# A change to a kernel

A Trainium2 kernel in raw Bass. Each change is traced through the code before it is run; then its result is given, and at the end why.

## The inputs

The reference program's inputs, by name, type and shape:

~~~text
x: float32 [32, 64, 256]
ctx_1024: float32 [32, 1601, 256]
L0_xattn_Wq: float32 [256, 256]
L0_xattn_bq: float32 [256]
L0_xattn_Wk: float32 [256, 256]
L0_xattn_bk: float32 [256]
L0_xattn_Wv: float32 [256, 256]
L0_xattn_bv: float32 [256]
L0_xattn_gamma: float32 [256]
L0_xattn_beta: float32 [256]
L0_attn_w_kv: float32 [256, 512]
L0_attn_w_q: float32 [128, 256]
L0_attn_b_q: float32 [128]
L0_attn_w_out: float32 [256, 256]
L0_attn_b_out: float32 [256]
L0_ffn_router_w: float32 [16, 256]
L0_ffn_router_bias: float32 [16]
L0_ffn_up_proj: float32 [16, 256, 128]
L0_ffn_gate_proj: float32 [16, 256, 128]
L0_ffn_down_proj: float32 [16, 128, 256]
L0_ffn_sh_gate: float32 [256, 256]
L0_ffn_sh_up: float32 [256, 256]
L0_ffn_sh_down: float32 [256, 256]
~~~

## The kernel

This version passes the check below. Parts that the changes do not touch are left out, as marked.

~~~python
from contextlib import ExitStack
import concourse.bass as bass
from concourse import mybir
def perceiver_layer(nc, t, out):
    fp32 = mybir.dt.float32
    i32 = mybir.dt.int32
    u32 = mybir.dt.uint32
    ALU = mybir.AluOpType
    ACT = mybir.ActivationFunctionType
    AX = mybir.AxisListType
    x_in, ctx_in = t["x"], t["ctx_1024"]
    NL, NB, D = x_in.shape
    KEYS = ctx_in.shape[1]
    P = 128
    DH = D // P
    TOK = NL * NB
    PAIRS = TOK // P
    KT = KEYS // P
# ... lines 19 to 25 left out
    KG = 4
    EARLY = 5
    KPARTS = [range(lo, min(lo + KG, KT + 1)) for lo in range(0, KT + 1, KG)]
# ... lines 29 to 38 left out
    CHUNKS = (4, 5, 5, 2)
# ... lines 40 to 50 left out
    with cross:
# ... lines 52 to 55 left out
        banks = cross.enter_context(nc.psum_tensor("banks", [P, 8 * 512], fp32))
        bank = [banks[:, 512 * n:512 * n + 512] for n in range(8)]
# ... lines 58 to 186 left out
        S = bank[0:QUADS]
        T = bank[4:6]
        U = bank[6]
# ... lines 190 to 211 left out
        qT_copied = sem("qT_copied")
# ... lines 213 to 223 left out
        probT_done = sem("probT_done")
        probT_copied = sem("probT_copied")
        pv_done = sem("pv_done")
        rowsum_ready = sem("rowsum_ready")
        rinv_ready = sem("rinv_ready")
        Un_ready = sem("Un_ready")
# ... lines 230 to 242 left out
        masks_ready = sem("masks_ready")
        w_qp_ready = sem("w_qp_ready")
        prep_done = sem("prep_done")
        prep_copied = sem("prep_copied")
        smalls_ready = sem("smalls_ready")
        zeroed = sem("zeroed")
        x1b_ready = sem("x1b_ready")
        xnT2_done = sem("xnT2_done")
        xnT2_copied = sem("xnT2_copied")
        vrep_done = sem("vrep_done")
        v_blk_ready = sem("v_blk_ready")
        qN_done = sem("qN_done")
        qN_copied = sem("qN_copied")
        n2T_copied = sem("n2T_copied")
        q2_done = sem("q2_done")
        q2_copied = sem("q2_copied")
        k2_done = sem("k2_done")
        k2_copied = sem("k2_copied")
        k_blk_ready = sem("k_blk_ready")
        s2_done = sem("s2_done")
        head_max_ready = sem("head_max_ready")
        shifted_ready = sem("shifted_ready")
        exp2_done = sem("exp2_done")
        head_sum_ready = sem("head_sum_ready")
        head_inv_ready = sem("head_inv_ready")
        attnT_done = sem("attnT_done")
        attnT_copied = sem("attnT_copied")
        pv2_done = sem("pv2_done")
        o_copied = sem("o_copied")
        oT_done = sem("oT_done")
        oT_copied = sem("oT_copied")
        proj_done = sem("proj_done")
        x2_ready = sem("x2_ready")
        stat2_ready = sem("stat2_ready")
        mv2_ready = sem("mv2_ready")
        var2_ready = sem("var2_ready")
        rstd2_ready = sem("rstd2_ready")
        n2_ready = sem("n2_ready")
        n2a_ready = sem("n2a_ready")
        n2b_ready = sem("n2b_ready")
        experts_loaded = sem("experts_loaded")
        blank_ready = sem("blank_ready")
        blanked = sem("blanked")
        n2T_done = sem("n2T_done")
        logitsT_done = sem("logitsT_done")
        logitsT_copied = sem("logitsT_copied")
        logits_done = sem("logits_done")
        logits_ready = sem("logits_ready")
        best_ready = sem("best_ready")
        best_at_ready = sem("best_at_ready")
        chosen_ready = sem("chosen_ready")
        before_done = sem("before_done")
        gap_ready = sem("gap_ready")
        gap_exp = sem("gap_exp")
        mix_ready = sem("mix_ready")
        tiles_step = sem("tiles_step")
        place_step = sem("place_step")
        place_ready = sem("place_ready")
        expert_step = sem("expert_step")
        dest_ready = sem("dest_ready")
        scattered = sem("scattered")
        shared_up_done = sem("shared_up_done")
        shared_silu = sem("shared_silu")
        shared_hid_ready = sem("shared_hid_ready")
        shared_done = sem("shared_done")
        shared_added = sem("shared_added")
        rowT_done = sem("rowT_done")
        rowT_copied = sem("rowT_copied")
        dest_copied = sem("dest_copied")
        gu_done = sem("gu_done")
        silu_done = sem("silu_done")
        hid_ready = sem("hid_ready")
        hidT_done = sem("hidT_done")
        hidT_copied = sem("hidT_copied")
        down_done = sem("down_done")
        y_ready = sem("y_ready")
        mixed_ready = sem("mixed_ready")
        written = sem("written")
        kv_loaded = [sem(f"kv_loaded{r}") for r in range(KV_RING)]
        row_loaded = [sem(f"row_loaded{r}") for r in range(ROWS)]
# ... lines 323 to 329 stand in the diff
        def columns(c):
            return (c % DH) * P + (c // DH) * Q
        @block.sync
        def _(sp):
            rows = x_in.rearrange("l b c -> (l b) c").rearrange("(i p) c -> p i c", p=P)
            for to, of in ((wq, "L0_xattn_Wq"), (wk, "L0_xattn_Wk")):
                sp.dma_start(to[:, :, :], t[of].rearrange("(k p) f -> p k f", p=P)).then_inc(qk_loaded, 16)
            def load_x(n):
                sp.dma_start(x_all[:, 4 * n:4 * n + 4, :], rows[:, 4 * n:4 * n + 4, :]).then_inc(x_loaded[n], 16)
            def load_part(i, r, g):
                pair = ctx_in[bass.ds(2 * i, 2)]
                ks = KPARTS[g]
                if ks[0] < KT:
                    sp.dma_start(ring[:, r, :, ks[0]:ks[-1] + 1, :].rearrange("p b k c -> p b (k c)"),
                                 pair[:, 0:KT * P, :].rearrange("b (p k) c -> p b k c", k=KT)[:, :, ks[0]:ks[-1] + 1, :]
                                 .rearrange("p b k c -> p b (k c)")).then_inc(ctx_loaded[r], 16)
                else:
                    sp.dma_start(ring[0:TAIL, r, :, KT, :],
                                 pair[:, KT * P:KEYS, :].rearrange("b p c -> p b c")).then_inc(ctx_loaded[r], 16)
            def load(i, r):
                for g in range(len(KPARTS)):
                    load_part(i, r, g)
            def load_q(i, r):
                for a in range(QUADS):
                    sp.dma_start(q_rep[Q * a:Q * a + Q, r, :, :].rearrange("p c s -> p (c s)"), q_of(i)).then_inc(q_loaded[r], 16)
            def store(k):
                sp.wait_ge(n1_ready, k + 1)
                cols = mid.rearrange("(s l) c -> l s c", l=NL)
                for b in range(2):
                    sp.dma_start(cols[bass.ds(2 * k + b, 1)].squeeze(0),
                                 stage[64 * b:64 * b + 64, :, :].rearrange("p a c -> p (a c)")).then_inc(stored, 16)
            sp.sem_inc(stored, 32)
            def store_q(n):
                m = STAGED[n]
                sp.wait_ge(qT_copied, 2 * n + 2)
                to = q_dram[4 * n:4 * n + 4].rearrange("i j (a x) -> j i a x", a=QUADS)
                for a in range(QUADS):
                    sp.dma_start(to[:, :, a, :], q_stage[m][Q * a:Q * a + Q].rearrange("j i d s -> j i (d s)"))\
                        .then_inc(q_stored[m], 16)
            load_x(0)
            load_x(1)
            sp.wait_ge(tails_ready, RING)
            load(0, 0)
            load_x(2)
            load_x(3)
            load(1, 1)
            sp.wait_ge(wT_done, 2)
            load(2, 2)
            sp.dma_start(wv[:, :, :], t["L0_xattn_Wv"].rearrange("(k p) f -> p k f", p=P)).then_inc(rest_loaded, 16)
            for to, of in ((bv_b, "L0_xattn_bv"), (gamma_b, "L0_xattn_gamma"), (beta_b, "L0_xattn_beta")):
                sp.dma_start(to[:, :], t[of].partition_broadcast(P)).then_inc(rest_loaded, 16)
            sp.dma_start(bq2_col[:, :], t["L0_attn_b_q"].rearrange("(p a) -> p a", a=1)).then_inc(rest_loaded, 16)
            sp.dma_start(bout_b[:, :], t["L0_attn_b_out"].partition_broadcast(P)).then_inc(rest_loaded, 16)
            sp.dma_start(rbias_b[:, :], t["L0_ffn_router_bias"].partition_broadcast(P)).then_inc(rest_loaded, 16)
            store_q(2)
            store_q(3)
            def follow(i, r, stores=True):
                sp.wait_ge(block_used, (i - RING + 1) * BLOCKS)
                load_q(i, r)
                if stores:
                    store(i - RING - 2)
                for g in range(len(KPARTS)):
                    sp.wait_ge(pv_done, (i - RING) * len(KPARTS) + (g + 1))
                    load_part(i, r, g)
            follow(RING, 0, stores=False)
            sp.wait_ge(q_stored[1], 16 * QUADS)
            sp.wait_ge(q_stored[0], 4 * 16 * QUADS)
            follow(RING + 1, 1, stores=False)
            for i in range(RING + 2, RING + 4):
                follow(i, i % RING)
            with sp.Fori(0, (PAIRS - RING - 4) // RING) as it:
                for u in range(RING):
                    follow(it * RING + (RING + 4 + u), (RING + 4 + u) % RING)
            store(PAIRS - RING - 2)
            store(PAIRS - RING - 1)
            sp.wait_ge(pv_done, (PAIRS - 2) * len(KPARTS))
            for to, of in zip(raw_weights, ("attn_w_out", "ffn_sh_gate", "ffn_sh_up", "ffn_sh_down")):
                sp.dma_start(to, t["L0_" + of].rearrange("(k p) c -> p k c", p=P)).then_inc(prep_loaded, 16)
            sp.dma_start(w_q, t["L0_attn_w_q"]).then_inc(prep_loaded, 16)
            for q in range(GB):
# ... lines 410 to 460 left out
            for n, size in enumerate(CHUNKS):
                first = sum(CHUNKS[:n])
                for k in range(TOPK):
                    sp.dma_start(y_all[k][:, first:first + size, :],
                                 y_dram[k * TOK:(k + 1) * TOK, :].rearrange("(g p) c -> p g c", p=P)[:, first:first + size, :])\
                        .then_inc(y_loaded[n], 16)
            for n, size in enumerate(CHUNKS):
                first = sum(CHUNKS[:n])
                sp.wait_ge(mixed_ready, TOPK * (first + size))
                for q in range(GB):
                    sp.dma_start(out.rearrange("l (g q) c -> q l g c", q=GB)[q][:, first:first + size, :],
                                 x2_all[NL * q:NL * q + NL, first:first + size, :]).then_inc(written, 16)
# ... lines 473 to 595 left out
        def _(act):
# ... lines 597 to 606 left out
            def rows_turned(n):
                for dh in range(DH):
                    act.wait_ge(xnT_done, n + 1)
                    act.copy(xnT[:, n % 2, dh, :], T[dh][:, :]).then_inc(xnT_copied, 1)
            def query_blocks(n):
# ... lines 612 to 614 left out
                for dc in range(DH):
                    act.wait_ge(qT_done, 2 * n + dc + 1)
                    act.activation(q_stage[m][:, :, dc, :], bank[6 + dc][:, :].rearrange("p (i s) -> p i s", i=4),
                                   ACT.Identity, bias=bqk_col[:, dc:dc + 1]).then_inc(qT_copied, 1)
            def store_q(n, lo, hi):
                m = STAGED[n]
                act.wait_ge(qT_copied, 2 * n + 2)
# ... lines 622 to 645 left out
            def turned_out(i):
                for g, ks in enumerate(KPARTS):
                    rows = P if ks[0] < KT else TAIL
                    act.wait_ge(probT_done, i * len(KPARTS) + (g + 1))
                    act.copy(probT[0:rows, ks[0]:ks[-1] + 1, :].rearrange("p a b -> p (a b)"),
                             PT_BANKS[g][0:rows, 0:len(ks) * P]).then_inc(probT_copied, 1)
# ... lines 652 to 736 left out
                if ahead:
                    act.wait_ge(rowT_done, s + 1)
                    act.copy(rowT[:, p].rearrange("p a b -> p (a b)"), bank[p][:, 0:D]).then_inc(rowT_copied, 1)
                if back1:
                    act.wait_ge(gu_done, s)
                    act.activation(silu_g[:, 1 - p, :], bank[3 - p][:, 0:HID], ACT.Silu).then_inc(silu_done, 1)
            def hidden_out(k, p):
                act.wait_ge(hidT_done, k + 1)
                act.copy(hidT[:, p, :], bank[4 + p][:, 0:P]).then_inc(hidT_copied, 1)
            turn(0, 0, back1=False)
            turn(1, 1)
            with act.Fori(1, SLOTS // 2) as it:
                for p in range(2):
                    turn(it * 2 + p, p)
                    hidden_out(it * 2 + (p - 2), p)
            for s in range(SLOTS // 2 * 2, SLOTS + 2):
                turn(s, s % 2, s < SLOTS, s < SLOTS + 1)
                hidden_out(s - 2, s % 2)
        @block.tensor
        def _(pe):
            pe.wait_ge(const_step, 5)
            pe.wait_ge(qk_loaded, 32)
            for of, to in ((wq, 0), (wk, 1)):
                for kd in range(DH):
                    for fc in range(DH):
                        last = pe.transpose(bank[to][:, fc * D + kd * P:fc * D + kd * P + P],
                                            of[:, kd, fc * P:fc * P + P], ident[:, :])
                last.then_inc(wT_done, 1)
            pe.wait_ge(wT_copied, 2)
            for kd in range(DH):
                for fc in range(DH):
                    last = pe.matmul(bank[2][:, kd * D:kd * D + D], wqT[:, fc, kd * P:kd * P + P], wkT[:, fc, :],
                                     start=fc == 0, stop=fc == DH - 1)
            last.then_inc(wqk_done, 1)
            def key_bias():
                pe.wait_ge(bk_rep_ready, 1)
                for fc in range(DH):
                    pe.matmul(bank[3][:, 0:D], bk_rep[:, fc, :], wqT[:, fc, :], start=fc == 0, stop=fc == DH - 1)
                for fc in range(DH):
                    last = pe.matmul(bank[3][:, D:D + 1], bk_rep[:, fc, :], bq_col[:, fc:fc + 1],
                                     start=fc == 0, stop=fc == DH - 1)
                last.then_inc(wqk_done, 1)
            def queries_turned(n):
                pe.wait_ge(xn_ready, 4 * n + 4)
                if n >= 1:
                    pe.wait_ge(xnT_copied, 2 * n)
                for dh in range(DH):
                    for a in range(4):
                        last = pe.transpose(T[dh][:, a * P:a * P + P], xn_all[:, 4 * n + a, dh * P:dh * P + P], ident[:, :])
                last.then_inc(xnT_done, 1)
            def queries_projected(n, dc):
                pe.wait_ge(xnT_copied, 2 * n + 2)
                if n >= 1:
                    pe.wait_ge(qT_copied, 2 * n - 1 + dc)
                for k in range(DH):
                    last = pe.matmul(bank[6 + dc][:, :], wqk[:, k, dc * P:dc * P + P], xnT[:, n % 2, k, :],
                                     start=k == 0, stop=k == DH - 1)
                last.then_inc(qT_done, 1)
            def queries_of(n):
                for dc in range(DH):
                    queries_projected(n, dc)
            queries_turned(0)
            pe.wait_ge(qkb_loaded, 32)
            for dc in range(DH):
                for fc in range(DH):
                    last = pe.matmul(bank[3][:, 300 + dc:301 + dc], wkT[:, fc, dc * P:dc * P + P], bq_col[:, fc:fc + 1],
                                     start=fc == 0, stop=fc == DH - 1)
            last.then_inc(wqk_done, 1)
            pe.wait_ge(wqk_copied, 2)
            queries_of(0)
            key_bias()
            queries_turned(1)
            queries_of(1)
            def scores(i, r, round_):
                pe.wait_ge(q_loaded[r], (round_ + 1) * 16 * QUADS)
                for c in range(BLOCKS):
                    pe.wait_ge(block_ready, i * BLOCKS + (c + 1))
                    for a in range(QUADS):
                        mine = slice(Q * a, Q * a + Q)
                        for b in range(2):
# ... lines 817 to 832 stand in the diff
                            last = pe.matmul(U[64 * b:64 * b + 64, 0:D], probT[0:rows, k, 64 * b:64 * b + 64],
                                             ring[0:rows, r, b, k, :], start=k == 0, stop=k == KT)
                    last.then_inc(pv_done, 1)
            def flip(i):
                pe.wait_ge(Un_ready, i + 1)
                for dh in range(DH):
                    last = pe.transpose(M[:, dh * P:dh * P + P], Un[:, dh * P:dh * P + P], ident[:, :])
                last.then_inc(UT_done, 1)
            def project(i):
                pe.wait_ge(UT_copied, i + 1)
                for k in range(DH):
                    last = pe.matmul(M[:, D:2 * D], UT[:, k, :], wv[:, k, :], start=k == 0, stop=k == DH - 1)
# ... lines 845 to 851 stand in the diff
                        pe.wait_ge(res_ready, i - 2)
                    flip(i - 2)
                if back1:
                    pe.wait_ge(Un_ready, i - 1)
                    weigh(i - 1, (r - 1) % RING)
                if back2:
                    project(i - 2)
                if ahead:
                    turn_probs(i)
            pe.wait_ge(bk_row_copied, 1)
            scores(0, 0, 0)
# ... lines 863 to 870 stand in the diff
            queries_of(3)
            pe.wait_ge(qT_copied, 4 * DH)
            weigh(0, 0)
            pe.wait_ge(xnT_copied, 4 * DH)
            turn_probs(1)
            pe.wait_ge(rest_loaded, 112)
            turn(2, 2, 0, back3=False)
            with pe.Fori(0, (PAIRS - RING) // RING) as it:
                for u in range(RING):
                    turn(it * RING + (RING + u), u, it + 1)
            turn(PAIRS - 1, (PAIRS - 1) % RING, (PAIRS - 1) // RING)
            turn(PAIRS, PAIRS % RING, None, ahead=False)
            turn(PAIRS + 1, (PAIRS + 1) % RING, None, ahead=False, back1=False)
            pe.wait_ge(prep_loaded, 16 * (GB + 6))
            pe.wait_ge(w_qp_ready, 1)
            for k in range(DH):
                pe.transpose(T[0][:, k * QD:k * QD + QD],
                             w_qp[:, k * P:k * P + P], ident[:, :])
                pe.transpose(T[0][:, 256 + k * NE:256 + k * NE + NE], router_w[:, k * P:k * P + P], ident[0:NE, 0:NE])
            pe.transpose(T[0][:, 300:300 + NP], w_kv4, ident[0:NP, 0:NP]).then_inc(prep_done, 1)
            for m, of in enumerate(raw_weights):
                for kd in range(DH):
                    for fc in range(DH):
                        last = pe.transpose(bank[m][:, fc * D + kd * P:fc * D + kd * P + P],
                                            of[:, kd, fc * P:fc * P + P], ident[:, :])
                last.then_inc(prep_done, 1)
            def rows_in(i, r, round_):
                pe.wait_ge(kv_loaded[r], round_ * 32 + 32)
                for dh in range(DH):
                    last = pe.transpose(bank[0][:, dh * P:dh * P + P], kv_in[:, r, dh * P:dh * P + P], ident[:, :])
                last.then_inc(xnT2_done, 1)
            def values(i, r):
                for b in range(GB):
                    mine = slice(NL * b, NL * b + NL)
                    last = pe.matmul(bank[1 + b][0:HG * NP, 0:D], w_rep[mine, :, :].rearrange("p h n -> p (h n)"),
                                     kv_in[mine, r, :], start=True, stop=True)
                last.then_inc(vrep_done, 1)
            def queries(i):
                pe.wait_ge(xnT2_copied, i + 1)
                for k in range(DH):
                    last = pe.matmul(bank[0][:, D:D + P], w_qT[:, k, :], x_nT[:, k, :], start=k == 0, stop=k == DH - 1)
                last.then_inc(q2_done, 1)
            def query_rows(i, p):
                pe.wait_ge(q2_copied, i + 1)
                pe.transpose(bank[0][:, D + P:D + P + QD], q_T[:, p, :], ident[:, :]).then_inc(qN_done, 1)
            def keys(i):
                pe.wait_ge(qN_copied, i + 1)
                pe.matmul(bank[0][:, 0:GB * NP], q_nat,
                          w_pick[:, :, :].rearrange("p b n -> p (b n)"), start=True, stop=True).then_inc(k2_done, 1)
            def group_scores(k, p):
                pe.wait_ge(k_blk_ready, k + 1)
                for b in range(GB):
                    last = pe.matmul(bank[5][NL * b:NL * b + NL, 0:HEADS * NP], q_T[:, p, NL * b:NL * b + NL],
                                     k_blk[:, b].rearrange("p h n -> p (h n)"), start=True, stop=True)
                last.then_inc(s2_done, 1)
            def attn_turned(k):
                pe.wait_ge(exp2_done, k + 1)
                flat = attn.rearrange("p h n -> p (h n)")
                for j, (h, n) in enumerate(GROUPS):
                    last = pe.transpose(bank[6][0:n * NP, j * P:j * P + P], flat[:, h * NP:(h + n) * NP], ident[:, :])
                last.then_inc(attnT_done, 1)
            def weighted(k, u):
                pe.wait_ge(attnT_copied, k + 1)
                pe.wait_ge(v_blk_ready, k + 1)
                for b in range(GB):
                    for j, (h, n) in enumerate(GROUPS):
                        last = pe.matmul(bank[7][NL * b:NL * b + NL, h * DV:(h + n) * DV], attnT[0:n * NP, j, NL * b:NL * b + NL],
                                         v_blk[u][0:n * NP, b, h:h + n, :].rearrange("p h v -> p (h v)"), start=True, stop=True)
                last.then_inc(pv2_done, 1)
            def out_turned(k):
                pe.wait_ge(o_copied, k + 1)
                for dh in range(DH):
                    last = pe.transpose(bank[7][:, D + dh * P:D + dh * P + P], o_sb[:, dh * P:dh * P + P], ident[:, :])
                last.then_inc(oT_done, 1)
            def out_product(k):
                pe.wait_ge(oT_copied, k + 1)
                for j in range(DH):
                    last = pe.matmul(bank[4][:, D:2 * D], oT[:, j, :], w_outT[:, j, :], start=j == 0, stop=j == DH - 1)
                last.then_inc(proj_done, 1)
            def normed_turned(k):
# ... lines 951 to 954 left out
            def turn(i, r, round_, first=False, ahead=True, back1=True, back2=True, back3=True, back4=True, back5=True):
                p = r % 2
                if ahead:
                    if not first:
# ... lines 959 to 967 left out
                if ahead:
                    if not first:
# ... lines 970 to 1093 left out
            def back(s, p, e, first=False):
                pe.wait_ge(hidT_copied, s + 1)
                if not first:
# ... lines 1097 to 1099 left out
            def turn(s, r, round_, ahead=True, back1=True, back2=True, back3=True, back5=True, experts=None):
# ... lines 1101 to 1105 left out
                if back3:
                    back(s - 3, 1 - p, experts[1][r] if experts else expert_of(s - 3), first=not back5)
# ... lines 1108 to 1126 left out
        def _(dve):
# ... lines 1128 to 1139 left out
            def small_operands():
                dve.wait_ge(prep_done, 1)
                dve.wait_ge(zeroed, 5)
                for b in range(GB):
                    mine = slice(NL * b, NL * b + NL)
                    dve.tensor_copy(w_pick[mine, b, :], T[0][mine, 300:300 + NP]).then_inc(smalls_ready, 1)
                    dve.tensor_copy(w_rep[mine, :, :], T[0][mine, 300:300 + NP].unsqueeze(1).broadcast_to([NL, HG, NP]))\
                        .then_inc(smalls_ready, 1)
                dve.tensor_copy(w_qT[:, :, :].rearrange("p a b -> p (a b)"), T[0][:, 0:DH * QD]).then_inc(smalls_ready, 1)
                dve.tensor_copy(router_T[:, :, 0:NE], T[0][:, 256:256 + DH * NE].rearrange("p (k e) -> p k e", k=DH))\
# ... lines 1150 to 1156 left out
            def block_turned(i, r, c, round_):
                if c == 0:
                    dve.wait_ge(ctx_loaded[r], round_ * 16 * len(KPARTS) + 16 * len(KPARTS))
# ... lines 1160 to 1182 left out
            def normalise(k):
                dve.wait_ge(pv_done, (k + 1) * len(KPARTS))
                dve.wait_ge(rinv_ready, k + 1)
                dve.tensor_scalar(Un[:, :], U[:, 0:D], rinv[:, 0:1], None, ALU.mult).then_inc(Un_ready, 1)
# ... lines 1187 to 1272 left out
            def normed(k, first=False):
                dve.wait_ge(rstd2_ready, k + 1)
                if not first:
# ... lines 1276 to 1283 left out
            def head_inverse(k, first=False):
                dve.wait_ge(head_sum_ready, k + 1)
                if not first:
# ... lines 1287 to 1313 left out
            def turn(i, u, ahead=True, back1=True, back2=True, back4=True):
# ... lines 1315 to 1320 left out
                if back4:
                    normed(i - 4, first=back4 == "first")
                if back2:
                    head_sums(i - 2)
                    head_inverse(i - 2, first=back2 == "first")
# ... lines 1326 to 1330 left out
            for i in range(4):
                turn(i, i, True, i >= 1, "first" if i == 2 else i > 2, False)
            for i in range(4, 8):
                turn(i, i - 4, back4="first" if i == 4 else True)
# ... lines 1335 to 1337 left out
            def top_values(n, first, size):
                dve.wait_ge(logits_done, n)
                by_block = [P, size, GB, NE]
                last = slice(first, first + size)
# ... lines 1342 to 1345 left out
                for g in range(4 * first, 4 * (first + size)):
                    dve.max(best[:, g, :], logits[:, g, :]).then_inc(best_ready, 1)
            def top_places(first, size):
                for g in range(4 * first, 4 * (first + size)):
# ... lines 1350 to 1428 left out
            def result(s, r, round_, first=False):
                if not first:
# ... lines 1431 to 1433 left out
            def turn(s, r, round_, first=False):
                dest_of(s, r, round_)
                hidden(s - 1, (r - 1) % 2)
                result(s - 3, (r - 3) % ROWS, round_ - (1 if r < 3 else 0), first)
            for s in range(ROWS):
# ... lines 1439 to 1441 left out
                if s >= 3:
                    result(s - 3, s - 3, 0, first=True)
            for s in range(ROWS, 2 * ROWS):
                turn(s, s % ROWS, 1, first=s < ROWS + 3)
# ... lines 1446 to 1454 left out
            for n, size in enumerate(CHUNKS):
                first = sum(CHUNKS[:n])
                dve.wait_ge(y_loaded[n], 16 * TOPK)
                dve.wait_ge(mix_ready, 3)
                for k in range(TOPK):
                    for a in range(size):
                        g = first + a
                        if k:
                            dve.wait_ge(mixed_ready, TOPK * first + a + 1)
# ... lines 1464 to 1485 left out
~~~

## The check

Each version is built for the chip and then run in the instruction-level simulator with its race detector on. The run must end, and the outputs must be finite and agree with the reference within bounds. A version can fail by a data race, a semaphore race, a deadlock, NaN or inf, wrong values, a read of memory that it has not written, or a refusal by the build. The simulator fills memory that was never written with NaN and refuses most reads of bytes that still belong to an earlier tile.

## Change 1, to the kernel above

~~~diff
--- before.py
+++ after.py
@@ -323,7 +323,7 @@
         y_sent = [sem(f"y_sent{r}") for r in range(ROWS)]
         y_loaded = [sem(f"y_loaded{n}") for n in range(len(CHUNKS))]
         block = cross.enter_context(nc.Block())
-        PT_BANKS = (bank[0], bank[1], T[0], T[1])
+        PT_BANKS = (bank[0], T[0], T[1], U[:, D:2 * D])
         STAGED = (0, 1, 0, 0)
         def q_of(i):
             return q_dram[bass.ds(i, 1)].squeeze(0)
@@ -817,16 +817,18 @@
                             last = pe.matmul(S[a][64 * b:64 * b + 64, 0:KW[a]], q_rep[mine, r, c, 64 * b:64 * b + 64],
                                              ctxT[mine, c, b, 0:KW[a]], start=c == 0, stop=c == BLOCKS - 1)
                     last.then_inc(block_used, 1)
-            def turn_probs(i):
+            def turn_probs(i, first=False):
                 pe.wait_ge(exp_done, (i + 1) * len(EXPS))
                 for g, ks in enumerate(KPARTS):
+                    if g == len(KPARTS) - 1 and not first:
+                        pe.wait_ge(Un_ready, i)
                     for a, k in enumerate(ks):
                         rows = P if k < KT else TAIL
                         last = pe.transpose(PT_BANKS[g][0:rows, a * P:a * P + P], prob[:, k * P:k * P + rows], ident[:, :])
                     last.then_inc(probT_done, 1)
             def weigh(i, r):
+                pe.wait_ge(probT_copied, (i + 1) * len(KPARTS))
                 for g, ks in enumerate(KPARTS):
-                    pe.wait_ge(probT_copied, i * len(KPARTS) + (g + 1))
                     for k in ks:
                         rows = P if k < KT else TAIL
                         for b in range(2):
@@ -845,7 +847,7 @@
                 last.then_inc(res_done, 1)
             def turn(i, r, round_, ahead=True, back1=True, back2=True, back3=True):
                 if ahead:
-                    pe.wait_ge(probT_copied, (i - 1) * len(KPARTS) + 2)
+                    pe.wait_ge(probT_copied, (i - 1) * len(KPARTS) + 1)
                     scores(i, r, round_)
                 if back2:
                     if back3:
@@ -863,8 +865,9 @@
             queries_turned(2)
             queries_of(2)
             pe.wait_ge(xnT_copied, 3 * DH)
-            turn_probs(0)
-            pe.wait_ge(probT_copied, 2)
+            pe.wait_ge(qT_copied, 3 * DH)
+            turn_probs(0, first=True)
+            pe.wait_ge(probT_copied, 1)
             scores(1, 1, 0)
             pe.wait_ge(probT_copied, 4)
             queries_turned(3)
~~~

### Trace

1. The diff, in order.
- `PT_BANKS` becomes `(bank[0], T[0], T[1], U[:, D:2 * D])`: group 1 moves from bank 1 to bank 4, group 2 from bank 4 to bank 5, group 3 from bank 5 to the upper half of bank 6.
- `turn_probs` gains `first` and a PE wait `Un_ready >= i` before its last group.
- `weigh` waits once for `(i + 1) * len(KPARTS)` on `probT_copied` and drops the per-group waits.
- `turn` waits for `+ 1` instead of `+ 2` on `probT_copied` before `scores`.
- The prologue gains `pe.wait_ge(qT_copied, 3 * DH)`, passes `first=True`, and waits for 1 instead of 2 before `scores(1, 1, 0)`.

2. Shapes of the new view. The prologue's wait for `probT_copied` 4 after pair 0 fits `len(KPARTS)` = 4. `load_part` treats a part either as whole tiles or, in the `else`, as the tail alone; a part mixing both would slice past `k=KT`. With `KG` = 4 this gives KT = 12 and parts 0-3, 4-7, 8-11, {12}.
The last group therefore has one block, 128 columns. `M[:, D:2 * D]` and `bank[4][:, D:2 * D]` fit a 512-column bank with D = 256, so `U[:, D:2 * D]` has 256 columns. 128 fit.
Groups 1 and 2 need 512 columns each, and T[0] and T[1] are whole banks. `S`, `T` and `U` are bound before `PT_BANKS`. The operands are fp32 transposes into PSUM and ScalarE reads from it, both legal.

3. Does anyone read the new places under old names? `turned_out` reads `PT_BANKS[g][0:rows, 0:len(ks) * P]`, with rows = TAIL for the last group, exactly the region the transpose writes. Writer and reader share the tuple, so both moved together.

4. Bank 6 is now shared by `U[:, 0:D]` (written by `weigh`, read by DVE in `normalise`) and the tail of probT (written by PE, read by ACT). The Trainium skill says that two engines in one bank and quadrant collide even on disjoint columns, so each pair needs an order.
- PE tail transpose of pair i against DVE `normalise(i - 1)`: `.then_inc(Un_ready, 1)` makes the count i once pair i-1 is normalised; PE waits `Un_ready >= i`. At i = 1 it waits for 1; at i = 7 for 7; at PAIRS-1 for PAIRS-1. Ordered.
- ACT copy of the tail of pair i against DVE `normalise(i - 1)`: ACT waits `probT_done` (i+1)*4, raised after that PE wait. Ordered.
- PE `weigh(i)` against the ACT copy of the tail of pair i: `pe.wait_ge(probT_copied, (i + 1) * len(KPARTS))`, 4 for pair 0, 8 for pair 1. This is before the first matmul, so the old per-group overlap that would collide is gone.
- DVE `normalise(i)` against the ACT copy of tail i: `pv_done` of pair i follows that wait.
- DVE `normalise(i)` against ACT tail i+1: covered by the first two.

5. Can a transpose into the upper half harm an accumulation in the lower half? The Trainium skill says a starting matmul clears the written-bits of the whole bank on its quadrants. The accumulation in U opens at `start=k == 0` and closes at `k == KT`, all inside one `weigh`. In a turn PE issues `weigh(i - 1)`, `project(i - 2)`, then `turn_probs(i)`, so no group is open across a transpose. The next `weigh(i)` starts afresh in both 64-partition halves. PE writes land in issue order by the skill. Closed.

6. Banks 4 and 5. `turn_probs(i)` overwrites T[0] and T[1]; `weigh(i - 1)` in the same turn has already waited for all four copies of pair i-1. For pair 1, `weigh(0, 0)` waited for 4. `queries_turned(2)`'s contents are guarded by `xnT_copied` 3*DH before `turn_probs(0)`; those of `queries_turned(3)` by 4*DH before `turn_probs(1)`. `queries_turned(3)` itself follows `probT_copied` 4.

7. Is `+ 1` enough before `scores(i)`? Scores fill banks 0 to 3. Only group 0 of pair i-1 lies there now, and its copy makes the count (i-1)*4+1: 1 for i = 1, 5 for i = 2. ACT copies groups in order. The former contents of banks 1 to 3 were scores of pair i-1, whose exponentials PE had awaited with `exp_done` in `turn_probs(i - 1)`. Closed.

8. Prologue of bank 6. `queries_projected` writes `bank[6 + dc]`, all 512 columns. After `queries_of(2)`, `qT_copied` 6 means ACT has read both banks of n = 2, so the tail of pair 0 may be written. `queries_of(3)` writes bank 6 again; before it stands `probT_copied` 4, so the tail of pair 0 is out. Then `qT_copied` 8 precedes `weigh(0, 0)`. `first=True` skips a wait for 0, with no earlier normalise to order.

9. Do the new waits close a cycle? `Un_ready >= i` needs `normalise(i - 1)`, which needs `pv_done` i*4, raised by `weigh(i - 1)` earlier on the same PE queue, and `rinv_ready` i, from row sums of pair i-1. For `turn_probs(1)`, `weigh(0, 0)` stands before it.
The old first wait for that value was in `flip(i - 1)`, one `scores(i + 1)` later. A cycle would need DVE to wait for `scores(i + 1)` ahead of `normalise(i - 1)`. The DVE turn order is left out; nothing printed shows that order.

10. The added `qT_copied` 6: ACT must run `query_blocks(2)` before it blocks on `probT_done` of pair 0. Its prologue order is left out as well. `queries_of(2)` is issued before this wait, so its own producer is ahead. No printed line contradicts it.
The moved `weigh` wait needs `turned_out(i)` to finish its four groups. Group 3 depends only on `turn_probs(i)`, already issued. SP's `pv_done` waits keep their counts, because four increments per pair remain.

11. After the loop: `weigh(PAIRS - 1)` has waited for all copies before the prep transposes reuse bank 4 and banks 0 to 3, and `flip(PAIRS - 1)` has waited for the last `Un_ready`. Later phases keep their own waits.

12. Weighing. Every new sharing of bank 6 has an ordering line. The riskiest access is the tail transpose beside `normalise(i - 1)`, closed by `pe.wait_ge(Un_ready, i)`; beside it stands the ACT read against `weigh`, closed by the all-groups wait. The residual risk is a deadlock through the omitted ACT or DVE orders. The forecast is a pass.

Verdict before the run: it passes the check (chance of passing: 77 in 100).

### Result

The version passed the check. It also gave the right result on a Trainium2 chip.

## Why change 1 passed

A near version failed with a data race:

~~~text
PsumBankConflict: PSUM bank conflict (core 0): DVE READ(banks) and the earlier PE WRITE(banks) both use PSUM bank 6, partitions 0-31, and nothing orders them: the earlier instruction is PE instruction #248 and engine DVE is only synchronized with PE instructions through #235.
Prior Instruction I-1942 :  PE Matmult out=[dt.float32@banks_set+3328:[[4096, 65], [1, 128]]] in=[dt.float32@ident_set:[[128, 128], [1, 128]], dt.float32@prob_set+1536:[[3328, 128], [1, 65]]] start_tensor_calc=True stop_tensor_calc=True is_transpose=True tile_size=(128, 128) tile_position=(0, 0)  update:S[probT_done]++1
[cut]
~~~

From that version to this one:

~~~diff
--- before.py
+++ after.py
@@ -818,7 +818,9 @@
                                              ctxT[mine, c, b, 0:KW[a]], start=c == 0, stop=c == BLOCKS - 1)
                     last.then_inc(block_used, 1)
-            def turn_probs(i):
+            def turn_probs(i, first=False):
                 pe.wait_ge(exp_done, (i + 1) * len(EXPS))
                 for g, ks in enumerate(KPARTS):
+                    if g == len(KPARTS) - 1 and not first:
+                        pe.wait_ge(Un_ready, i)
                     for a, k in enumerate(ks):
                         rows = P if k < KT else TAIL
@@ -826,6 +828,6 @@
                     last.then_inc(probT_done, 1)
             def weigh(i, r):
+                pe.wait_ge(probT_copied, (i + 1) * len(KPARTS))
                 for g, ks in enumerate(KPARTS):
-                    pe.wait_ge(probT_copied, i * len(KPARTS) + (g + 1))
                     for k in ks:
                         rows = P if k < KT else TAIL
@@ -865,5 +867,5 @@
             pe.wait_ge(xnT_copied, 3 * DH)
             pe.wait_ge(qT_copied, 3 * DH)
-            turn_probs(0)
+            turn_probs(0, first=True)
             pe.wait_ge(probT_copied, 1)
             scores(1, 1, 0)
~~~

The weak place is bank 6, which now holds both `U[:, 0:D]`, read by DVE in `normalise`, and the tail block of probT in `U[:, D:2 * D]`, written by PE and read by ACT. The columns are disjoint, but the Trainium skill's PSUM page says that two engines in one bank and quadrant at the same time collide even so.

The near version lacked `pe.wait_ge(Un_ready, i)`. Its message names a PE transpose of 65 rows reading `prob` from column 1536 with `update:S[probT_done]++1`, which is the tail block (12 × 128 = 1536), against a DVE read of bank 6. That DVE read is likely `normalise` of the preceding pair, since the message prints no DVE instruction. The new wait holds the tail transpose of pair i until `normalise(i - 1)` has raised `Un_ready` to i, and ACT's copy follows through `probT_done`.

The other added line, `pe.wait_ge(probT_copied, (i + 1) * len(KPARTS))` ahead of `weigh`'s first matmul, keeps PE's writes to `U` away from ACT's tail copy. `normalise(i)`, which waits for the pair's last `pv_done`, stays behind that copy, as it already did under the per-group waits. A version with only one of the two waits was not run.

The trace in hindsight. The forecast was right. Step 4 decided it: it paired the engines in bank 6 and closed each pair with a printed wait. Step 9's "one `scores(i + 1)` later" holds against `turn`, where `scores` precedes `flip(i - 2)`. Step 2's part sizes fit the message: 65 rows from column 1536 is block 12 alone. Step 9 (the DVE turn order) and step 10 (the ACT prologue order) rested on left-out lines; the run settles both, since no deadlock arose. Step 6 leans on ACT having read the earlier contents of banks 4 and 5, which `xnT_copied` (in the prologue) and `probT_copied` show in print. The chip run gave the right result as well.

To carry over. When a PSUM tile moves into the free columns of a bank that another engine reads, list every pair of engines in that bank and find for each the wait that orders them, in both directions around the loop.
